# A change to a kernel

A Trainium2 kernel in raw Bass. Each change is traced through the code before it is run; then its result is given, and at the end why.

## The inputs

From the reference program:

~~~python
kernel_name = 'mk_flamingo_gated_d2_seqx_r4_d79ab9'
~~~

The reference program's inputs, by name, type and shape:

~~~text
x: float32 [16, 256, 256]
ctx_1024: float32 [16, 77, 256]
mask_Bx1xSxS2_if1: int32 [16, 1, 256, 77]
mask_1x1xSxS2_ik0: int32 [1, 1, 256, 77]
g_xattn: float32 [2]
g_ffn: float32 [2]
L0_xattn_Wq: float32 [256, 256]
L0_xattn_Wk: float32 [256, 256]
L0_xattn_Wv: float32 [256, 256]
L0_xattn_Wo: float32 [256, 256]
L0_xattn_bo: float32 [256]
L0_ffn_gate_w: float32 [8, 256]
L0_ffn_gate_up_w: float32 [8, 2048, 256]
L0_ffn_down_w: float32 [8, 256, 1024]
L1_xattn_wq_w: float32 [256, 256]
L1_xattn_wq_b: float32 [256]
L1_xattn_wk_w: float32 [256, 256]
L1_xattn_wk_b: float32 [256]
L1_xattn_wv_w: float32 [256, 256]
L1_xattn_wv_b: float32 [256]
L1_xattn_wo_w: float32 [256, 256]
L1_xattn_wo_b: float32 [256]
L1_ffn_w_freq_real: float32 [256, 256]
L1_ffn_w_freq_imag: float32 [256, 256]
L1_ffn_bias: float32 [256]
~~~

## The kernel

This version passes the check below. Parts that the changes do not touch are left out, as marked.

~~~python
from contextlib import ExitStack
import numpy as np
import concourse.bass as bass
from concourse import mybir
F32 = mybir.dt.float32
F16 = mybir.dt.float16
BF16 = mybir.dt.bfloat16
I32 = mybir.dt.int32
U32 = mybir.dt.uint32
ALU = mybir.AluOpType
ACT = mybir.ActivationFunctionType
AX = mybir.AxisListType.X
P = 128
NB, S, D = 16, 256, 256
S2 = 77
H, DH = 16, 16
KC = D // P
QT = S // P
HC = H // KC
E, F = 8, 1024
FC = F // P
TILES = 2 * NB + 3 * E
CAP = NB * S + S
# ... lines 24 to 27 left out
ROOT = 0.25
MROW = 96
MK = MROW + H
GP = 2 * H // 4
ROWS = HC * S2
CHUNKS = (0, P, 2 * P, 3 * P, ROWS - P)
NCH = len(CHUNKS)
GS = KC * NCH // 2
NW = 8
PASSES = ((0, 0), (0, 1), (1, 0))
POOL_LOW = ()
# ... lines 39 to 44 stand in the diff
         ("v0", "v1", "k00", "k10", "v2", "v3", "k01", "k11", "v4", "v5", "v6", "v7", "k02", "k12"))
NU = len(UNITS[0])
LOW_PIECES = ((0, 1, 1, 1, 1, 1, 1, 0), (0, 1, 1, 1, 1, 1, 1, 0))
C_ID, C_UT, C_ONE, C_SEL, C_IOTA, C_BASE, C_MH = 0, 128, 256, 384, 392, 400, 408
C_END = C_MH + H * S2
# ... lines 50 to 60 left out
class Batch:
    def __init__(self, layer, i, half, par):
        self.i, self.par = i, par
# ... lines 64 to 66 left out
        self.layer, self._half = layer, half
    def after(self, k):
        up = (self.par + k) // 2
        return Batch(self.layer, self.i + k, self._half + up, (self.par + k) % 2)
def at(layer, i):
    return Batch(layer, i, i // 2, i % 2)
# ... lines 73 to 84 left out
class Chain:
    def __init__(self, eng, sem, per, i, wait=None):
        self.eng, self.sem, self.per, self.i, self.k = eng, sem, per, i, 0
        self.wait = wait or type(eng).wait_ge
    def link(self, ins):
        self.k += 1
        assert self.k <= self.per, self.sem
        ins.then_inc(self.sem, 1)
        self.wait(self.eng, self.sem, self.i * self.per + self.k)
    def end(self):
        assert self.k == self.per, (self.k, self.per)
def build(nc, a, out):
# ... lines 97 to 100 left out
    x1_d = nc.dram_tensor("x1_scratch", (NB * S, D), F32, kind="Internal").ap()
    xs_d = nc.dram_tensor("expert_in", (E * CAP, D), F32, kind="Internal").ap()
    ys_d = nc.dram_tensor("expert_out", (TILES * S, D), F32, kind="Internal").ap()
    def rows(dram, start):
        return dram[bass.ds(start, S), :].rearrange("(p t) d -> p t d", t=QT)
# ... lines 106 to 108 left out
    with ExitStack() as ctx:
        def sb(name, shape, dt):
            return ctx.enter_context(nc.sbuf_tensor(name, shape, dt))
        def sem(name):
            return ctx.enter_context(nc.semaphore(name))
        bank = [ctx.enter_context(nc.psum_tensor(f"bank{i}", [P, 512], F32)) for i in range(8)]
        b_t, b_proj, b_small = bank[0], bank[1], bank[2]
        b_s, b_top, b_pv = bank[3:5], bank[5], bank[6:8]
        b_f = bank[3:6]
        cst = sb("cst", [P, C_END], F32)
        ident = cst[:, C_ID:C_ID + P]
        identb = sb("identb", [P, P], BF16)
        utb = sb("utb", [P, P], BF16)
# ... lines 122 to 128 stand in the diff
        we_flat = sb("we", [P, 2, 3 * 2 * 2048], F16)
        we = we_flat[:].rearrange("p b (k i n) -> p b k i n", k=3, i=2)
# ... lines 131 to 158 left out
        qT = sb("qT", [P, 2, 2, KC, S], F16)
        vall = sb("vall", [S2, NB, 2, H, DH], F16)
        kbd = sb("kbd", [P, 2, 2, KC, HC, S2], F16)
        vbd = sb("vbd", [P, 2, KC, 2, NPC, DH + 1], F16)
        places = sb("places", [S2, NPC, P], F16)
        mrhs = sb("mrhs", [MK, S], BF16)
# ... lines 165 to 171 left out
        h2T = sb("h2T", [P, KC, S], F32)
        ob = sb("ob", [P, 2, QT, D], F32)
        wg = sb("wg", [P, KC, E], F32)
        lg = sb("lg", [P, QT, E], F32)
# ... lines 176 to 179 left out
        pick = sb("pick", [P, QT, E], BF16)
        carry = sb("carry", [P, E], F32)
        rank = sb("rank", [P, QT, E], F32)
# ... lines 183 to 202 left out
        tbl = sb("tbl", [1, 2 * E + 1], I32)
        zeros = sb("zeros", [P, QT, D], F32)
# ... lines 205 to 208 left out
        xs = tiles[:, 0:512].rearrange("p (t n) -> p t n", t=QT)
        ysb = tiles[:, 512:1024].rearrange("p (t n) -> p t n", t=QT)
        xT = tiles[:, 1024:1536].bitcast(F16).rearrange("p (i c n) -> p i c n", i=2, c=KC)
        ge = tiles[:, 1536:2048].rearrange("p (b n) -> p b n", b=2)
        a32 = tiles[:, 2048:2560].rearrange("p (b n) -> p b n", b=2)
        act16 = tiles[:, 2560:3584].bitcast(F16).rearrange("p (b i n) -> p b i n", b=4, i=2)
# ... lines 215 to 219 left out
        s.consts_in = sem("consts_in")
# ... lines 221 to 223 left out
        s.mask_heads_in = sem("mask_heads_in")
        s.mask_heads = sem("mask_heads")
        s.bulk_product = sem("bulk_product")
        s.bulk_high = sem("bulk_high")
        s.bulk_low = sem("bulk_low")
        s.attention_weights_in = sem("attention_weights_in")
        s.late_weights_in = sem("late_weights_in")
        s.fourier_in = sem("fourier_in")
# ... lines 232 to 251 left out
        s.normed_high = sem("normed_high")
        s.queries = sem("queries")
        s.queries_high = sem("queries_high")
        s.queries_low = sem("queries_low")
# ... lines 256 to 260 left out
        s.top_scores = sem("top_scores")
        s.maxima = sem("maxima")
        s.mask_turned = sem("mask_turned")
        s.mask_ready = sem("mask_ready")
# ... lines 265 to 268 left out
        s.weighted_values = sem("weighted_values")
# ... lines 270 to 273 left out
        s.row_update = sem("row_update")
# ... lines 275 to 279 left out
        s.normed_after_high = sem("normed_after_high")
        s.table_zeroed = sem("table_zeroed")
        s.logits = sem("logits")
        s.picked = sem("picked")
        s.prefix = sem("prefix")
        s.placed = sem("placed")
        s.scattered_even = sem("scattered_even")
        s.scattered_odd = sem("scattered_odd")
        s.fourier_out = sem("fourier_out")
        s.final_rows = sem("final_rows")
        s.final_stored_even = sem("final_stored_even")
# ... lines 291 to 293 left out
        s.route_step = sem("route_step")
# ... lines 295 to 301 left out
        s.root_step = sem("root_step")
        s.root_after_step = sem("root_after_step")
# ... lines 304 to 309 stand in the diff
        s.first_rows_in = sem("first_rows_in")
# ... lines 311 to 313 left out
        s.expert_weights = sem("expert_weights")
        s.first_high = sem("first_high")
        s.tile_turned = sem("tile_turned")
        s.tile_in = sem("tile_in")
# ... lines 318 to 321 left out
        s.product = sem("product")
        s.activation = sem("activation")
        s.down = sem("down")
        s.expert_rows = sem("expert_rows")
        s.expert_rows_stored = sem("expert_rows_stored")
        s.credits_given = sem("credits_given")
        s.count_step = sem("count_step")
        used = []
        def wait_apart(eng, which, value):
            eng.wait_ge(which, value)
            if not isinstance(value, int):
                used.append(1)
                n = 2 + len(used) % 128
                if eng is nc.vector:
                    eng.memset(cell[0:1, n:n + 1], 0.0)
                else:
                    eng.tensor_tensor(cell[0:1, n:n + 1], cell[0:1, 1:2], cell[0:1, 1:2], ALU.add)
        s_scat = (s.scattered_even, s.scattered_odd)
# ... lines 340 to 343 left out
        s_x1st = (s.update_stored_even, s.update_stored_odd)
# ... lines 345 to 348 left out
        def a_place(g):
            return b_top[:, 0:4 * S2] if g % 2 == 0 else b_small[:, 0:4 * S2]
        def pad(eng, first, end):
# ... lines 352 to 360 stand in the diff
                return src[:, 0:n1 - n0], kall[:, 0, m, n0:n1], kall[:, 1, m, n0:n1]
            b0 = 2 * int(name[1])
            return (src[0:S2].rearrange("p (b h d) -> p b h d", b=2, h=H),
# ... lines 364 to 368 left out
        def weights_low(eng, b, g):
            if eng is nc.gpsimd:
                wait_apart(eng, s.weights, b.n * GS + g + 1)
# ... lines 372 to 377 left out
        def _(sp):
            def load(b):
                src = (x_d, x1_d)[b.layer]
# ... lines 381 to 407 left out
            def base(b):
# ... lines 409 to 413 left out
                src = rows(x_d, b.i * S) if b.layer == 0 else xin[:, b.par]
                sp.dma_start(xb[:, b.par], src).then_inc(s_base[b.par], 16)
            def spread(b):
                if not (isinstance(b.n, int) and b.n < 2):
                    sp.wait_ge(s.scores, GS * (b.n - 1))
# ... lines 419 to 422 left out
            def clear(b):
                n = TILES * S // NB
                dst = ys_d[bass.ds(b.i * n, n), :].rearrange("(p t) d -> p t d", p=P)
# ... lines 426 to 431 stand in the diff
                    spread(b.after(1))
                if tail:
                    keep(b.after(-1))
# ... lines 435 to 441 left out
            def keep(b):
                sp.wait_ge(s.row_update, b.n + 1)
                sp.dma_start(rows(x1_d, b.i * S), x1[:, b.par]).then_inc(s_x1st[b.par], 16)
            base(at(0, 0))
            sp.wait_ge(s.pool_setup, 5)
            sp.wait_ge(s.bulk_low, 2)
# ... lines 448 to 470 stand in the diff
            def step1(b, front, tail, pre, ld):
                if front:
                    spread(b.after(1))
                if front:
                    base(b.after(1))
                if ld:
                    if not tail:
                        sp.wait_ge(s.normed, NB + 2)
                    sp.wait_ge(s_base[(b.par + 1) % 2], 16 * (b.after(1).half + 1))
# ... lines 480 to 500 left out
        def _(pool):
            def fetch(expert, part, stage):
                if part < 2:
                    src = a["guT"][bass.ds(expert * D + part * P, P), :]
                    dst = wes[stage]
                else:
                    src = a["dnT"][bass.ds(expert * F, F), :].rearrange("(c p) n -> p c n", p=P)
                    dst = wes[stage].rearrange("p (c n) -> p c n", c=FC)
                pool.dma_start(dst, src).then_inc(s_win[part], 16)
# ... lines 510 to 519 left out
            def scatter(b, t):
                if t == 0:
                    wait_apart(pool, s.placed, b.i + 1)
                    if isinstance(b.i, int) and b.i == 0:
                        pool.wait_ge(s.short_zeroed, 16 * E)
                for k in range(2):
                    pool.indirect_dma_start(
                        out=xs_d, out_offset=bass.IndirectOffsetOnAxis(
                            ap=slot[:, b.par, 2 * t + k:2 * t + k + 1], axis=0),
                        in_=h2[:, b.par, t], in_offset=None).then_inc(s_scat[b.par], 16)
# ... lines 530 to 538 left out
            def step(b, front, tail, pre, ld):
                pv = b.after(-1)
                if b.layer == 0 and isinstance(b.i, int) and b.i in (14, 15):
# ... lines 542 to 549 stand in the diff
                    root(b.after(2))
# ... lines 551 to 557 stand in the diff
            pool.memset(bm[:], 0.0).then_inc(s.pool_setup, 1)
            pool.dma_start(gates[:], a["gates"].partition_broadcast(P)).then_inc(s.small_inputs_in, 16)
            for k, name in enumerate(BIASES):
# ... lines 561 to 563 left out
            pool.memset(kbd[:], 0.0).then_inc(s.pool_setup, 1)
# ... lines 565 to 567 left out
            fetch(0, 0, 0)
            for e in range(E):
# ... lines 570 to 585 stand in the diff
                    fetch(e, part, part)
            pool.wait_ge(s.tiles_counted, 1)
            tend = pool.value_load(tbl[0:1, E:E + 1], min_val=1, max_val=TILES)
            wait_apart(pool, s.expert_rows_stored, (tend + 1) * 16)
# ... lines 590 to 597 left out
        def _(act):
# ... lines 599 to 602 left out
            def h_norm(b):
                act.wait_ge(s.query_scale, b.n + 1)
                if not (isinstance(b.n, int) and b.n < 1):
                    act.wait_ge(s.normed_turned, b.n)
                for t in range(QT):
                    ins = act.activation(h[:, t], xin[:, b.par, t], ACT.Identity,
                                         bias=nq[:, t:t + 1], scale=rq[:, t:t + 1])
                ins.then_inc(s.normed, 1)
# ... lines 611 to 724 left out
            act.activation(brow16[:, 0], brow32, ACT.Copy, scale=SCALE).then_inc(s.act_setup, 1)
# ... lines 726 to 740 stand in the diff
                               ACT.Copy).then_inc(s.fourier_read, 1)
# ... lines 742 to 746 left out
            def x_hi(g):
                act.wait_ge(s.tile_turned, g + 2)
                act.activation(xT[:, 0], b_t[:].rearrange("p (c n) -> p c n", c=KC),
                               ACT.Copy).then_inc(s.tile_high, 1)
            act.wait_ge(s.credits_given, 1)
            act.wait_ge(s.table_zeroed, 16 * NB)
            def next_high(e, par, k):
                part, half = k // 2, k % 2
# ... lines 755 to 814 left out
        def _(dve):
# ... lines 816 to 821 left out
            def combine(b):
# ... lines 823 to 827 left out
                for k in range(2):
                    for t in range(QT):
                        ins = dve.scalar_tensor_tensor(
# ... lines 831 to 842 left out
            def mask_flags(b):
                dve.wait_ge(s_xin[b.par], 32 * (b.half + 1))
                if not (isinstance(b.n, int) and b.n < 1):
                    dve.wait_ge(s.mask_step, 4 * b.n)
                ch = Chain(dve, s.mask_step, 4, b.n)
                ch.link(dve.tensor_scalar(eqf[:], mraw[:, b.par], 0, None, ALU.is_equal))
                ch.link(dve.tensor_reduce(full[:], eqf[:], AX, ALU.min))
                dve.tensor_scalar(nbig[:], full[:], BIG, -BIG, ALU.mult, ALU.add)
                ch.link(dve.tensor_scalar(nf[:], full[:], -1.0, 1.0, ALU.mult, ALU.add))
# ... lines 852 to 857 left out
            def pre_norm(b, first=False):
                ch = Chain(dve, s.norm_step, 1, b.n)
                dve.wait_ge(s.root, b.n + 1)
                if not first:
                    dve.wait_ge(s.normed, b.n)
                ch.link(dve.tensor_tensor(rq[:], rstd[:, 0], nf[:], ALU.mult))
                dve.scalar_tensor_tensor(nq[:], mv[:, 0, :, 0], -1.0, rq[:],
                                         ALU.mult, ALU.mult).then_inc(s.query_scale, 1)
# ... lines 866 to 882 left out
            def normalise(b):
# ... lines 884 to 890 left out
                for t in range(QT):
                    ins = dve.tensor_tensor(att[:, t].rearrange("p (h d) -> p h d", h=H), o[t][:, :, 0:DH],
                                            rden[:, t].unsqueeze(2).to_broadcast([P, H, DH]), ALU.mult)
                ins.then_inc(s.attended, 1)
            def residual(b):
                dve.wait_ge(s.attention_out, b.n + 1)
                dve.wait_ge(s_base[b.par], 16 * (b.half + 1))
                if b.layer == 0:
                    if not (isinstance(b.i, int) and b.i < 2):
                        dve.wait_ge(s_x1st[b.par], b.own * 16)
                gate = tgs[:, b.layer:b.layer + 1]
                dve.scalar_tensor_tensor(x1[:, b.par], b_proj[:].rearrange("p (t n) -> p t n", t=QT), gate,
                                         xb[:, b.par], ALU.mult, ALU.add).then_inc(s.row_update, 1)
                dve.wait_ge(s.row_update, b.n + 1)
                stats(1, x1, s.variance_after, b, b.par)
            def renorm(b):
                dve.wait_ge(s.root_after, b.n + 1)
                dve.scalar_tensor_tensor(nr[:], mv[:, 1, :, 0], -1.0, rstd[:, 1],
                                         ALU.mult, ALU.mult).then_inc(s.after_shift, 1)
# ... lines 910 to 916 stand in the diff
                ch.link(dve.max_index(topi[:, 1], top[:, 1], lg[:, 1]))
                dve.tensor_tensor(gap[:, bass.ds(b.i, 1)].rearrange("p o t -> p (o t)"),
                                  top[:, :, 1], top[:, :, 0], ALU.subtract)
                ch.link(dve.tensor_copy(topf[:], topi[:]))
                for k in range(2):
                    ins = dve.tensor_tensor(oh[:, :, k],
                                            cst[:, C_IOTA:C_IOTA + E].unsqueeze(1).to_broadcast([P, QT, E]),
                                            topf[:, :, k:k + 1].to_broadcast([P, QT, E]), ALU.is_equal)
                ch.link(ins)
                dve.tensor_tensor(pick[:], oh[:, :, 0], oh[:, :, 1], ALU.add).then_inc(s.picked, 1)
                ch.end()
# ... lines 928 to 936 stand in the diff
                ch.link(dve.tensor_reduce(slotf[:], sel2[:], AX, ALU.add))
                if not (isinstance(b.i, int) and b.i < 2):
                    dve.wait_ge(s_scat[b.par], b.own * 64)
                ch.link(dve.tensor_copy(slot[:, b.par], slotf[:].rearrange("p t k -> p (t k)")))
                dve.tensor_copy(slots[:, bass.ds(b.i, 1)].rearrange("p o k -> p (o k)"),
                                slot[:, b.par]).then_inc(s.placed, 1)
                ch.end()
            def recall(b):
                if not (isinstance(b.i, int) and b.i < 2):
                    dve.wait_ge(s_gat[b.par], b.own * 64)
                place = slots[:, bass.ds(b.i, 1)].rearrange("p o k -> p (o k)")
                dve.tensor_copy(slot[:, b.par], place).then_inc(s.places_recalled, 1)
            def finish(b):
                dve.wait_ge(s.fourier_out, b.i + 1)
                if not (isinstance(b.i, int) and b.i < 2):
                    dve.wait_ge(s_ost[b.par], b.own * 16)
                dve.scalar_tensor_tensor(ob[:, b.par], b_proj[:].rearrange("p (t n) -> p t n", t=QT),
                                         tgs[:, 3:4], x1[:, b.par],
                                         ALU.mult, ALU.add).then_inc(s.final_rows, 1)
            def q_low(b):
                low(qT[:, b.par, 1], qT[:, b.par, 0], b_proj, s.queries_low, s.queries_high, b.n, INV)
            def step(b, front, tail, pre, ld):
                nx, pv = b.after(1), b.after(-1)
                if ld and b.layer == 1:
                    recall(b.after(3))
                if pre and b.layer == 0:
                    mask_flags(b.after(2))
                w_low(b, 0)
                if tail:
# ... lines 966 to 971 stand in the diff
                    pre_stats(b.after(2))
                if front:
                    q_low(nx)
# ... lines 975 to 983 left out
                if front:
                    maxima(nx, 5)
                w_low(b, 4)
# ... lines 987 to 1000 stand in the diff
                    if b.layer == 0:
                        mask_rows(b.after(2))
                if b.layer == 0 and isinstance(b.i, int) and b.i == 0:
# ... lines 1004 to 1010 left out
                if b.layer == 0 and isinstance(b.i, int) and b.i >= 13:
                    part = b.i - 13
# ... lines 1013 to 1025 stand in the diff
                                  ALU.subtract).then_inc(s.dve_setup, 1)
            def weights_rest(k, count):
                dve.wait_ge(s.act_setup, count)
                dve.scalar_tensor_tensor(wat[:, k, 1].rearrange("p c n -> p (c n)"), wst[:, k], SCALE,
                                         wat[:, k, 0].rearrange("p c n -> p (c n)"),
# ... lines 1031 to 1036 stand in the diff
            bulk_low(0, 1)
            pre_norm(at(0, 0), True)
            dve.wait_ge(s.pool_setup, 4)
# ... lines 1040 to 1045 stand in the diff
            for n in range(5, 8):
                bulk_low(0, n)
            for n in range(4):
# ... lines 1049 to 1064 stand in the diff
            ch = Chain(dve, s.count_step, 19, 0)
            ch.link(dve.tensor_tensor(ntf[:], carry[:], cst[:, C_BASE:C_BASE + E], ALU.subtract))
            ch.link(dve.tensor_scalar(nti[:], ntf[:], float(S - 1), None, ALU.add))
            ch.link(dve.tensor_scalar(nti2[:], nti[:], 8, None, ALU.logical_shift_right))
            ch.link(dve.tensor_scalar(ntf[:], nti2[:], 3.0, None, ALU.max))
            ch.link(dve.memset(tsf[:], 0.0))
            ch.link(dve.memset(eqf[:, 0, 0:E], 1.0))
            ch.link(dve.tensor_tensor_scan(tsf[:, 1:E + 1], eqf[:, 0, 0:E], ntf[:], 0.0,
# ... lines 1073 to 1078 stand in the diff
            past = h[:].rearrange("p t n -> p (t n)")[:, 0:n * (E - 1)].rearrange("p (n e) -> p n e", n=n)
            ch.link(dve.tensor_tensor(past, slotx[:].unsqueeze(2).to_broadcast([P, n, E - 1]),
                                      cst[:, C_BASE + 1:C_BASE + E].unsqueeze(1).to_broadcast([P, n, E - 1]),
# ... lines 1082 to 1090 left out
            ch.link(dve.tensor_scalar(wone[:], wexp[:], 1.0, None, ALU.add))
            ch.link(dve.reciprocal(wone[:], wone[:]))
# ... lines 1093 to 1104 stand in the diff
                                  ALU.subtract).then_inc(s.tile_low, 1)
            def next_low(e, par, k):
                part, quarter = k // 4, k % 4
# ... lines 1108 to 1110 left out
                ins = dve.scalar_tensor_tensor(we[:, par, part, 1, n], wes[part][:, n], SCALE,
                                               we[:, par, part, 0, n], ALU.mult, ALU.subtract)
                if quarter == 3:
                    ins.then_inc(s.expert_weights, 1)
# ... lines 1115 to 1177 left out
        def _(pe):
# ... lines 1179 to 1187 left out
            def t_h2(b):
                pe.wait_ge(s.normed_after, b.n + 1)
                turn(b_t, h2[:, b.par]).then_inc(s.normed_after_turned, 1)
# ... lines 1191 to 1201 left out
            def bulk(layer, n):
# ... lines 1203 to 1207 left out
                if name[0] == "k":
# ... lines 1209 to 1213 left out
                    for k, (c, i, j) in enumerate(terms):
                        last = pe.matmul(dst, wat[:, 4 * layer + 1, i, c, m * P:(m + 1) * P],
                                         ctxs[:, j, c, n0:n1], start=k == 0 and not layer, stop=k == 5)
                else:
                    for t in range(2):
                        keys = slice((2 * int(name[1]) + t) * S2, (2 * int(name[1]) + t + 1) * S2)
                        if layer:
                            pe.matmul(dst[:, t], oneb[:, 0:S2], brows[:, B_VALUE], start=True, stop=False)
                        for k, (c, i, j) in enumerate(terms):
                            last = pe.matmul(dst[:, t], ctxs[:, i, c, keys],
                                             wat[:, 4 * layer + 2, j, c], start=k == 0 and not layer, stop=k == 5)
                last.then_inc(s.bulk_product, 1)
            def top_scores(b, g):
                t, q = g // 4, g % 4
                dst = a_place(g)
                if g == 0:
                    pe.wait_ge(s.queries_high, b.n + 1)
                    pe.wait_ge(s_kbd[b.par], 16 * HC * (b.half + 1))
                    if not (isinstance(b.n, int) and b.n < 1):
                        pe.wait_ge(s.mask_ready, b.n)
# ... lines 1234 to 1239 left out
            def t_mask(b):
                pe.wait_ge(s.maxima, GP * (b.n + 1))
                for t in range(QT):
                    last = pe.transpose(b_top[0:MK, 384 + 64 * t:384 + 64 * (t + 1)].bitcast(BF16),
# ... lines 1244 to 1263 stand in the diff
                    last = pe.matmul(b_t[:, n * 2 * DH:(n + 1) * 2 * DH], places[:, n],
                                     vall[:, bass.ds(b.i, 1), :, c * HC + hh], start=True, stop=True)
                last.then_inc(s.values_turned, 1)
            def values(b, g):
                if g == 0:
# ... lines 1269 to 1274 stand in the diff
                                  start=True, stop=False)
                if 2 * g <= NCH < 2 * g + 2:
                    pe.wait_ge(s.values_spread, KC * b.n + 2)
                pe.wait_ge(*low_done(b, g))
                for j in range(2):
# ... lines 1280 to 1283 left out
                    for t in range(QT):
                        dst = b_pv[t][:, head * (DH + 1):(head + n1 - n0) * (DH + 1)]
                        for n, (vi, pi) in enumerate(PASSES):
                            last = pe.matmul(dst, pr[:, g, pi, j * S + t * P:j * S + (t + 1) * P],
# ... lines 1288 to 1290 left out
            def t_att(b):
                pe.wait_ge(s.attended, b.n + 1)
                turn(b_t, att).then_inc(s.attended_turned, 1)
            def token_major(lhs, weight, row, done):
                for t in range(QT):
                    pe.matmul(b_proj[:, t * D:(t + 1) * D], oneb[:], brows[:, row], start=True, stop=False)
                    for c in range(KC):
                        last = pe.matmul(b_proj[:, t * D:(t + 1) * D], lhs[:, c, t * P:(t + 1) * P],
                                         weight[:, c], start=False, stop=c == KC - 1)
                last.then_inc(done, 1)
            def proj_o(b):
                pe.wait_ge(s.attended_high, b.n + 1)
# ... lines 1303 to 1319 stand in the diff
                if tail:
                    pe.wait_ge(s.values_spread, KC * b.n + 2)
# ... lines 1322 to 1332 stand in the diff
                    t_h(nx)
                scores(b, 2)
                scores(b, 3)
                if front:
                    if tail:
                        pe.wait_ge(s.row_update, pv.n + 1)
                    proj_q(nx)
                scores(b, 4)
                if front:
                    spread(nx, 0)
                    top_scores(nx, 0)
                    top_scores(nx, 1)
# ... lines 1345 to 1350 left out
                if tail:
                    if front:
                        pe.wait_ge(s.values_spread, KC * nx.n + 1)
                    t_h2(pv)
                if front:
                    top_scores(nx, 4)
                    top_scores(nx, 5)
# ... lines 1358 to 1368 stand in the diff
                values(b, 3)
                if front:
                    top_scores(nx, 7)
                    if not tail:
                        pe.wait_ge(s.values_spread, KC * nx.n + 1)
                    spread(nx, 1)
# ... lines 1375 to 1387 stand in the diff
            proj_q(b0)
            bulk(0, 5)
            pe.wait_ge(s.bulk_low, 3)
# ... lines 1391 to 1400 left out
            t_mask(b0)
# ... lines 1402 to 1424 stand in the diff
                    last = pe.matmul(b_f[2][:, m * D:(m + 1) * D], afT[:, w, c, m * P:(m + 1) * P],
                                     dft[:, (0, 2)[w], c], start=n == 0, stop=n == 3)
            last.then_inc(s.fourier_product, 1)
            pe.wait_ge(s.tiles_counted, 1)
            pe.wait_ge(s.credits_given, 1)
            def t_x(g):
                pe.wait_ge(s.tile_in, g * 16 + 16)
                turn(b_t, xs).then_inc(s.tile_turned, 1)
            gate_up = we
            def up(par, g, fc):
                pe.wait_ge(s.product, g * FC + ((fc + 6) if fc >= 3 else (7, 8, 6)[fc]))
                for half in range(2):
                    col = half * F + fc * P
                    high = [(c, i, 0) for c in range(KC) for i in range(2)]
                    for n, (c, i, j) in enumerate(high + [(c, 0, 1) for c in range(KC)]):
                        if fc == 0 and half == 0 and n == len(high):
                            pe.wait_ge(s.tile_low, g + 1)
                        last = pe.matmul(bank[1 + fc % 3][:, half * S:(half + 1) * S],
# ... lines 1443 to 1445 left out
            def down(par, g, fc):
                if fc == 0:
                    pe.wait_ge(s.expert_rows, g * 2 + 2)
                for n, (i, j) in enumerate(PASSES):
                    if n != 1:
                        pe.wait_ge(s.activation, g * (2 * FC) + (2 * fc + 1 + i))
                    for t in range(QT):
                        last = pe.matmul(bank[4 + t][:, 0:D], act16[:, fc % 4, i, t * P:(t + 1) * P],
# ... lines 1454 to 1478 left out
            for t in range(QT):
                last = pe.transpose(b_top[0:2, 384 + 64 * t:384 + 64 * (t + 1)].bitcast(BF16),
                                    nfb[:, t], identb[:])
            last.then_inc(s.unmasked_turned, 1)
# ... lines 1483 to 1487 left out
            spread(b1, 0)
# ... lines 1489 to 1495 stand in the diff
            steps(pe, 1, step)
            last1 = at(1, 15)
            t_att(last1)
            pe.wait_ge(s.final_rows, NB - 1)
            proj_o(last1)
            t_h2(last1)
            pe.wait_ge(s.normed_after_high, 2 * NB)
# ... lines 1503 to 1550 left out
    for name, value in laid.items():
        value = np.ascontiguousarray(value)
# ... lines 1553 to 1559 left out
~~~

## The check

Each version is built for the chip and then run in the instruction-level simulator with its race detector on. The run must end, and the outputs must be finite and agree with the reference within bounds. A version can fail by a data race, a semaphore race, a deadlock, NaN or inf, wrong values, a read of memory that it has not written, or a refusal by the build. The simulator fills memory that was never written with NaN and refuses most reads of bytes that still belong to an earlier tile.

## Change 1, to the kernel above

~~~diff
--- before.py
+++ after.py
@@ -39,6 +39,7 @@
 WHOLE = (0, 3, 4, 7)
 BIASES = ("bo0", "bo1", "fb", "bv", "bq", "bk")
 B_OUT, B_FOURIER, B_VALUE, B_QUERY, B_KEY = (0, 1), 2, 3, 4, 5
+C_LOGIT, C_RANK = 320, 336
 KEYS = NB * S2
 KEY_BLOCK = 512
 UNITS = (("k00", "k10", "v0", "k01", "k11", "v1", "v2", "v3", "k02", "k12", "v4", "v5", "v6", "v7"),
@@ -122,7 +123,7 @@
         oneb = sb("oneb", [P, P], BF16)
         mhead = sb("mhead", [MK, H, S2], BF16)
         mhalf = sb("mhalf", [P, QT], F32)
-        cell = sb("cell", [1, 130], F32)
+        cell = sb("cell", [1, 136], F32)
         gates = sb("gates", [P, 4], F32)
         tg = sb("tg", [P, 4], F32)
         tgs = sb("tgs", [P, 4], F32)
@@ -304,6 +305,7 @@
         s.combine_step = sem("combine_step")
         s.places_recalled = sem("places_recalled")
         s.padding_zeroed = sem("padding_zeroed")
+        s.first_padded = sem("first_padded")
         s.short_zeroed = sem("short_zeroed")
         s.tiles_counted = sem("tiles_counted")
         s.gap_exponential = sem("gap_exponential")
@@ -352,9 +354,12 @@
             with eng.Fori(first, end) as e:
                 row = eng.value_load(tbl[0:1, bass.ds(e + (E + 1), 1)], min_val=0, max_val=E * CAP - S)
                 eng.dma_start(rows(xs_d, row), zeros[:]).then_inc(s.padding_zeroed, 16)
+        def pad_first(eng):
+            row = eng.value_load(tbl[0:1, E + 1:E + 2], min_val=0, max_val=E * CAP - S)
+            eng.dma_start(rows(xs_d, row), zeros[:]).then_inc(s.first_padded, 16)
         def bulk_at(layer, n):
             name = UNITS[layer][n]
-            src = bank[((3, 4, 6, 7), (6, 7, 3, 2))[layer][n % 4]]
+            src = bank[((6, 7, 3, 4), (6, 7, 3, 2))[layer][n % 4]]
             if name[0] == "k":
                 m, n0 = int(name[1]), KEY_BLOCK * int(name[2])
                 n1 = min(KEYS, n0 + KEY_BLOCK)
@@ -426,6 +431,7 @@
                 sp.dma_start(dst, zeros[:, 0:1].to_broadcast([P, n // P, D])).then_inc(s.table_zeroed, 16)
             def step0(b, front, tail, pre, ld):
                 if isinstance(b.i, int) and b.i == 1:
+                    sp.wait_ge(s.bulk_low, NU)
                     sp.wait_ge(s.dve_setup, 6)
                     sp.dma_start(brows[0:2], brow16).then_inc(s.bias_rows_in, 16)
                 if front:
@@ -448,23 +454,26 @@
             spread(at(0, 0))
             sp.wait_ge(s.normed, 1)
             load(at(0, 2))
-            sp.wait_ge(s.bulk_low, NU)
             steps(sp, 0, step0)
             keep(at(0, 15))
-            for k in range(2):
-                sp.wait_ge(s_x1st[k], 16 * (NB // 2))
-            sp.wait_ge(s.tiles_counted, 1)
-            pad(sp, E // 2, E)
-            for k in range(2):
-                sp.wait_ge(s_scat[k], 64 * (NB // 2))
-            sp.wait_ge(s.padding_zeroed, 16 * E)
-            with sp.Fori(0, E) as e:
+            def tile_rows(e):
                 t0 = sp.value_load(tbl[0:1, bass.ds(e, 1)], min_val=0, max_val=TILES)
                 t1 = sp.value_load(tbl[0:1, bass.ds(e + 1, 1)], min_val=1, max_val=TILES)
                 with sp.Fori(t0, t1) as g:
                     sp.wait_ge(s.tile_turned, g + 1)
                     row = tile_row(e, g, t0)
                     sp.dma_start(xs, rows(xs_d, row)).then_inc(s.tile_in, 16)
+            sp.wait_ge(s.tiles_counted, 1)
+            pad_first(sp)
+            for k in range(2):
+                sp.wait_ge(s_scat[k], 64 * (NB // 2))
+            sp.wait_ge(s.first_padded, 16)
+            tile_rows(0)
+            sp.wait_ge(s.padding_zeroed, 16 * (E - 1))
+            with sp.Fori(1, E) as e:
+                tile_rows(e)
+            for k in range(2):
+                sp.wait_ge(s_x1st[k], 16 * (NB // 2))
             tend = sp.value_load(tbl[0:1, E:E + 1], min_val=1, max_val=TILES)
             sp.wait_ge(s.tile_turned, tend + 1)
             sp.dma_start(xs, rows(xs_d, 0)).then_inc(s.tile_in, 16)
@@ -542,8 +551,6 @@
                     pool.wait_ge(s.expert_weights, b.i - 13)
                     fetch(0, b.i - 13, 0)
                 late = b.layer == 0 and not (isinstance(b.i, int) and b.i < 2)
-                if late:
-                    scatter(b.after(-2), 0)
                 if tail:
                     ln_root(1, s.root_after, s.variance_after, pv)
                 if pre:
@@ -551,7 +558,8 @@
                 if ld and b.layer == 1:
                     gather(b.after(3))
                 if late:
-                    scatter(b.after(-2), 1)
+                    for t in range(QT):
+                        scatter(b.after(-2), t)
             pool.memset(cell[0:1, 1:2], 0.0).then_inc(s.pool_setup, 1)
             pool.memset(mhalf[:], -0.5).then_inc(s.pool_setup, 1)
             pool.memset(zeros[:], 0.0).then_inc(s.pool_setup, 1)
@@ -570,16 +578,19 @@
                 short = xs_d[e * CAP + S:e * CAP + 3 * S, :].rearrange("(p t) d -> p t d", p=P)
                 pool.dma_start(short, zeros[:, 0:1].to_broadcast([P, 2 * QT, D])).then_inc(s.short_zeroed, 16)
             steps(pool, 0, step)
+            pool.wait_ge(s.expert_weights, 3)
+            pool.wait_ge(s.weighted_values, GS * NB)
+            for part in range(2):
+                fetch(1, part, part)
             ln_root(1, s.root_after, s.variance_after, at(0, 15))
             for i in (14, 15):
                 for t in range(QT):
                     scatter(at(0, i), t)
-            pool.wait_ge(s.expert_weights, 3)
-            pool.wait_ge(s.weighted_values, GS * NB)
-            for part in range(2):
-                fetch(1, part, part)
             pool.wait_ge(s.fourier_product, 3)
+            pool.wait_ge(s.tile_in, 16)
             fetch(1, 2, 2)
+            pool.wait_ge(s.tile_in, 32)
+            pad(pool, 1, E)
             with pool.Fori(2, E) as e:
                 for part in range(3):
                     pool.wait_ge(s.expert_weights, e * 3 - 3 + (part + 1))
@@ -726,15 +737,13 @@
             for n in range(8, 12):
                 bulk_high(0, n)
             m_out(at(0, 0))
+            h_norm(at(0, 1))
             bulk_high(0, 12)
             bulk_high(0, 13)
-            h_norm(at(0, 1))
             steps(act, 0, step)
             a_hi(at(0, 15))
             h2_norm(at(0, 15))
             tail_out(at(0, 15))
-            act.wait_ge(s.tiles_counted, 1)
-            pad(act, 0, E // 2)
             for k in range(2):
                 act.wait_ge(s.fourier_product, k + 1)
                 act.activation(afT[:, k], b_f[k][:].rearrange("p (c n) -> p c n", c=KC),
@@ -910,7 +919,8 @@
             def route(b):
                 ch = Chain(dve, s.route_step, 5, b.i, wait_apart)
                 dve.wait_ge(s.logits, b.i + 1)
-                ch.link(dve.tensor_copy(lg[:], b_proj[:, 0:QT * E].rearrange("p (t e) -> p t e", t=QT)))
+                ch.link(dve.tensor_copy(lg[:], b_small[:, C_LOGIT:C_LOGIT + QT * E].rearrange(
+                    "p (t e) -> p t e", t=QT)))
                 dve.max(top[:, 0], lg[:, 0])
                 ch.link(dve.max(top[:, 1], lg[:, 1]))
                 dve.max_index(topi[:, 0], top[:, 0], lg[:, 0])
@@ -928,9 +938,10 @@
             def place(b):
                 ch = Chain(dve, s.place_step, 4, b.i)
                 dve.wait_ge(s.prefix, b.i + 1)
-                ch.link(dve.tensor_tensor(rank[:], b_proj[:, 16:32].rearrange("p (t e) -> p t e", t=QT),
+                ch.link(dve.tensor_tensor(rank[:], b_small[:, C_RANK:C_RANK + QT * E].rearrange(
+                    "p (t e) -> p t e", t=QT),
                                           carry[:].unsqueeze(1).to_broadcast([P, QT, E]), ALU.add))
-                dve.tensor_tensor(carry[:], carry[:], b_proj[:, 32:40], ALU.add)
+                dve.tensor_tensor(carry[:], carry[:], b_small[:, C_RANK + QT * E:C_RANK + 3 * E], ALU.add)
                 for k in range(2):
                     ins = dve.tensor_tensor(sel2[:, :, k], oh[:, :, k], rank[:], ALU.mult)
                 ch.link(ins)
@@ -966,6 +977,8 @@
                     residual(pv)
                 w_low(b, 1)
                 w_low(b, 2)
+                if b.layer == 0 and not (isinstance(b.i, int) and b.i < 2):
+                    place(b.after(-2))
                 if tail:
                     renorm(pv)
                 if pre:
@@ -987,14 +1000,11 @@
                 if front:
                     maxima(nx, 6)
                     maxima(nx, 7)
-                if tail:
-                    if b.layer == 0:
-                        route(pv)
-                    else:
-                        finish(pv)
+                if tail and b.layer == 1:
+                    finish(pv)
                 normalise(b)
                 if tail and b.layer == 0:
-                    place(pv)
+                    route(pv)
                 if ld and b.layer == 1:
                     combine(b.after(3))
                 if pre:
@@ -1013,13 +1023,8 @@
                     dve.wait_ge(s.first_high, part + 1)
                     dve.scalar_tensor_tensor(we[:, 0, part, 1], wes[0], SCALE, we[:, 0, part, 0],
                                              ALU.mult, ALU.subtract).then_inc(s.expert_weights, 1)
-            dve.wait_ge(s.consts_in, 16)
             dve.memset(brows[:], 0.0)
             dve.memset(nfT[:], 0.0)
-            dve.tensor_copy(identb[:], ident)
-            dve.tensor_copy(utb[:], cst[:, C_UT:C_UT + P])
-            dve.tensor_copy(oneb[:], cst[:, C_ONE:C_ONE + P])
-            dve.tensor_copy(carry[:], cst[:, C_BASE:C_BASE + E]).then_inc(s.consts_in, 1)
             for c in range(KC):
                 dve.wait_ge(s.act_setup, c + 1)
                 dve.tensor_tensor(ctxs[:, 1, c], ctx32[:, c], ctxs[:, 0, c],
@@ -1031,6 +1036,11 @@
                                          ALU.mult, ALU.subtract).then_inc(s.dve_setup, 1)
             for k in (1, 2):
                 weights_rest(k, k + 2)
+            dve.wait_ge(s.consts_in, 16)
+            dve.tensor_copy(identb[:], ident)
+            dve.tensor_copy(utb[:], cst[:, C_UT:C_UT + P])
+            dve.tensor_copy(oneb[:], cst[:, C_ONE:C_ONE + P])
+            dve.tensor_copy(carry[:], cst[:, C_BASE:C_BASE + E]).then_inc(s.consts_in, 1)
             pre_stats(at(0, 0))
             mask_flags(at(0, 0))
             bulk_low(0, 0)
@@ -1040,6 +1050,9 @@
             mask_rows(at(0, 0), True)
             bulk_low(0, 2)
             pre_stats(at(0, 1))
+            dve.wait_ge(s.mask_heads_in, 16)
+            dve.tensor_copy(mhead[:], cst[0:MK, C_MH:C_END].rearrange(
+                "p (h k) -> p h k", h=H)).then_inc(s.mask_heads, 1)
             bulk_low(0, 3)
             bulk_low(0, 4)
             q_low(at(0, 0))
@@ -1049,16 +1062,14 @@
                 maxima(at(0, 0), 2 * n)
                 maxima(at(0, 0), 2 * n + 1)
                 bulk_low(0, 8 + n)
-            dve.wait_ge(s.mask_heads_in, 16)
-            dve.tensor_copy(mhead[:], cst[0:MK, C_MH:C_END].rearrange(
-                "p (h k) -> p h k", h=H)).then_inc(s.mask_heads, 1)
+            mask_flags(at(0, 1))
+            pre_norm(at(0, 1))
             bulk_low(0, 12)
             bulk_low(0, 13)
-            mask_flags(at(0, 1))
-            pre_norm(at(0, 1))
             mask_rows(at(0, 1))
             steps(dve, 0, step)
             residual(at(0, 15))
+            place(at(0, 14))
             renorm(at(0, 15))
             route(at(0, 15))
             place(at(0, 15))
@@ -1073,6 +1084,10 @@
                                            ALU.mult, ALU.add))
             ch.link(dve.tensor_copy(tbl[0:1, 0:E + 1], tsf[0:1]))
             dve.tensor_copy(tbl[0:1, E + 1:2 * E + 1], carry[0:1, :]).then_inc(s.tiles_counted, 1)
+            for k, (credit, value) in enumerate((
+                    (s.product, FC), (s.down, FC), (s.tile_turned, 1), (s.expert_rows_stored, 16),
+                    (s.expert_rows, 2), (s.credits_given, 1))):
+                dve.memset(cell[0:1, 130 + k:131 + k], 0.0).then_inc(credit, value)
             ch.link(dve.tensor_scalar(shift[:], ntf[:], float(S), -float(CAP), ALU.mult, ALU.add))
             ch.link(dve.tensor_copy(slotx[:], slots[:].rearrange("p b k -> p (b k)")))
             n = NB * QT * 2
@@ -1093,12 +1108,6 @@
             ch.link(dve.tensor_scalar(wtok[:, :, :, 0], wone[:], tg[:, 2:3], None, ALU.mult))
             dve.tensor_tensor(wtok[:, :, :, 1], wtok[:, :, :, 0], wexp[:],
                               ALU.mult).then_inc(s.token_weights, 1)
-            dve.memset(ge[:, 0, 0:1], 0.0).then_inc(s.product, FC)
-            dve.memset(a32[:, 0, 0:1], 0.0).then_inc(s.down, FC)
-            dve.memset(xs[:, 0, 0:1], 0.0).then_inc(s.tile_turned, 1)
-            dve.memset(ysb[:, 0, 0:1], 0.0).then_inc(s.expert_rows_stored, 16)
-            dve.memset(xT[:, 0, 0, 0:1], 0.0).then_inc(s.expert_rows, 2)
-            dve.memset(act16[:, 0, 0, 0:1], 0.0).then_inc(s.credits_given, 1)
             def x_low(g):
                 dve.wait_ge(s.tile_high, g + 1)
                 dve.tensor_tensor(xT[:, 1], b_t[:].rearrange("p (c n) -> p c n", c=KC), xT[:, 0],
@@ -1244,20 +1253,28 @@
                                         bm[:, t], identb[:])
                 last.then_inc(s.mask_turned, 1)
             def scores(b, g):
+                def keys(j):
+                    c, start = (2 * g + j) // NCH, CHUNKS[(2 * g + j) % NCH]
+                    for n, (ki, qi) in enumerate(PASSES):
+                        pe.matmul(b_s[(b.par + g) % 2][:, j * S:(j + 1) * S],
+                                  kbd[:, b.par, ki, c].rearrange("p h k -> p (h k)")[:, start:start + P],
+                                  qT[:, b.par, qi, c], start=n == 0, stop=False)
+                def masked(j):
+                    c, start = (2 * g + j) // NCH, CHUNKS[(2 * g + j) % NCH]
+                    return pe.matmul(b_s[(b.par + g) % 2][:, j * S:(j + 1) * S],
+                                     mhead[:].rearrange("p h k -> p (h k)")[
+                                         :, c * ROWS + start:c * ROWS + start + P],
+                                     mrhs[:], start=False, stop=True)
                 if g == 0:
-                    pe.wait_ge(s.mask_ready, b.n + 1)
                     pe.wait_ge(s.queries_low, b.n + 1)
                     pe.wait_ge(s_kbd[b.par], 16 * HC * (b.half + 1))
                 if g >= 2:
                     pe.wait_ge(s.weights, b.n * GS + (g - 1))
                 for j in range(2):
-                    c, start = (2 * g + j) // NCH, CHUNKS[(2 * g + j) % NCH]
-                    dst = b_s[(b.par + g) % 2][:, j * S:(j + 1) * S]
-                    for n, (ki, qi) in enumerate(PASSES):
-                        pe.matmul(dst, kbd[:, b.par, ki, c].rearrange("p h k -> p (h k)")[:, start:start + P],
-                                  qT[:, b.par, qi, c], start=n == 0, stop=False)
-                    last = pe.matmul(dst, mhead[:].rearrange("p h k -> p (h k)")[
-                        :, c * ROWS + start:c * ROWS + start + P], mrhs[:], start=False, stop=True)
+                    keys(j)
+                    if g == 0 and j == 0:
+                        pe.wait_ge(s.mask_ready, b.n + 1)
+                    last = masked(j)
                 last.then_inc(s.scores, 1)
             def spread(b, c):
                 for n, (j, hh, r0, k0, size) in enumerate(PIECES):
@@ -1269,6 +1286,8 @@
                     if not (isinstance(b.n, int) and b.n < 1):
                         pe.wait_ge(s.attended, b.n)
                     pe.wait_ge(s.values_spread, KC * b.n + 1)
+                    if isinstance(b.i, int) and b.i == 0:
+                        pe.wait_ge(s.bulk_low, NU * (b.layer + 1))
                     flat = zeros[:].rearrange("p t n -> p (t n)")[:, P:P + H * (DH + 1)].bitcast(F16)
                     for t in range(QT):
                         pe.matmul(b_pv[t][:, 0:H * (DH + 1)], flat[:, 0:P], flat[:, 0:H * (DH + 1)],
@@ -1303,17 +1322,21 @@
                 token_major(aT, wfull(4 * b.layer + 3), B_OUT[b.layer], s.attention_out)
             def logits(b):
                 for t in range(QT):
+                    dst = b_small[:, C_LOGIT + t * E:C_LOGIT + (t + 1) * E]
                     for c in range(KC):
-                        last = pe.matmul(b_proj[:, t * E:(t + 1) * E], h2T[:, c, t * P:(t + 1) * P],
+                        last = pe.matmul(dst, h2T[:, c, t * P:(t + 1) * P],
                                          wg[:, c], start=c == 0, stop=c == KC - 1)
                 last.then_inc(s.logits, 1)
             def prefix(b):
                 pe.wait_ge(s.picked, b.i + 1)
-                pe.matmul(b_proj[:, 16:24], utb[:], pick[:, 0], start=True, stop=True)
-                pe.matmul(b_proj[:, 24:32], utb[:], pick[:, 1], start=True, stop=False)
-                pe.matmul(b_proj[:, 24:32], oneb[:], pick[:, 0], start=False, stop=True)
-                pe.matmul(b_proj[:, 32:40], oneb[:], pick[:, 0], start=True, stop=False)
-                pe.matmul(b_proj[:, 32:40], oneb[:], pick[:, 1], start=False, stop=True).then_inc(s.prefix, 1)
+                if not (isinstance(b.i, int) and b.i < 1):
+                    pe.wait_ge(s.placed, b.i)
+                first, second, total = (b_small[:, C_RANK + k * E:C_RANK + (k + 1) * E] for k in range(3))
+                pe.matmul(first, utb[:], pick[:, 0], start=True, stop=True)
+                pe.matmul(second, utb[:], pick[:, 1], start=True, stop=False)
+                pe.matmul(second, oneb[:], pick[:, 0], start=False, stop=True)
+                pe.matmul(total, oneb[:], pick[:, 0], start=True, stop=False)
+                pe.matmul(total, oneb[:], pick[:, 1], start=False, stop=True).then_inc(s.prefix, 1)
             def step(b, front, tail, pre, ld):
                 nx, pv = b.after(1), b.after(-1)
                 scores(b, 0)
@@ -1322,11 +1345,13 @@
                     t_att(pv)
                 scores(b, 1)
                 if tail:
-                    if not (isinstance(pv.i, int) and pv.i < 1):
-                        pe.wait_ge(s.final_rows if b.layer else s.placed, pv.i)
+                    if b.layer == 1 and not (isinstance(pv.i, int) and pv.i < 1):
+                        pe.wait_ge(s.final_rows, pv.i)
                     if b.layer == 0 and isinstance(b.i, int) and b.i == 1:
                         pe.wait_ge(s.bias_rows_in, 16)
                     proj_o(pv)
+                if b.layer == 0 and not (isinstance(b.i, int) and b.i < 2):
+                    prefix(b.after(-2))
                 if front:
                     if not tail:
                         pe.wait_ge(s.values_spread, KC * b.n + 2)
@@ -1358,11 +1383,11 @@
                 values(b, 2)
                 if tail:
                     pe.wait_ge(s.normed_after_high, pv.n + 1)
-                    if front:
-                        pe.wait_ge(s.queries_low, nx.n + 1)
                     if b.layer == 0:
                         logits(pv)
                     else:
+                        if front:
+                            pe.wait_ge(s.queries_low, nx.n + 1)
                         token_major(h2T, mf, B_FOURIER, s.fourier_out)
                 if front:
                     top_scores(nx, 6)
@@ -1375,13 +1400,11 @@
                 values(b, 4)
                 if front:
                     t_mask(nx)
-                if tail and b.layer == 0:
-                    prefix(pv)
-            pe.wait_ge(s.consts_in, 17)
             pe.wait_ge(s.dve_setup, 4)
             b0 = at(0, 0)
             for n in range(3):
                 bulk(0, n)
+            pe.wait_ge(s.consts_in, 17)
             t_h(b0)
             bulk(0, 3)
             bulk(0, 4)
@@ -1402,23 +1425,26 @@
             bulk(0, 12)
             bulk(0, 13)
             pe.wait_ge(s.mask_heads, 1)
-            pe.wait_ge(s.bulk_low, NU)
+            pe.wait_ge(s.bulk_low, NU - 2)
             steps(pe, 0, step)
             last0 = at(0, 15)
-            t_att(last0)
-            pe.wait_ge(s.placed, NB - 1)
-            proj_o(last0)
-            t_h2(last0)
-            pe.wait_ge(s.normed_after_high, NB)
-            logits(last0)
-            prefix(last0)
-            pe.wait_ge(s.fourier_in, 16 * 5)
-            for k, terms in enumerate((((0, 0), (1, 1)), ((1, 0), (0, 2)))):
+            def fourier(k):
+                terms = (((0, 0), (1, 1)), ((1, 0), (0, 2)))[k]
                 for m in range(KC):
                     for n, (c, w, f) in enumerate([(c, w, f) for c in range(KC) for w, f in terms]):
                         last = pe.matmul(b_f[k][:, m * D:(m + 1) * D], wf[:, w, c, m * P:(m + 1) * P],
                                          dft[:, f, c], start=n == 0, stop=n == 3)
                 last.then_inc(s.fourier_product, 1)
+            t_att(last0)
+            proj_o(last0)
+            prefix(at(0, 14))
+            pe.wait_ge(s.fourier_in, 16 * 5)
+            fourier(0)
+            t_h2(last0)
+            pe.wait_ge(s.normed_after_high, NB)
+            logits(last0)
+            prefix(last0)
+            fourier(1)
             pe.wait_ge(s.fourier_read, 2)
             for m in range(KC):
                 for n, (c, w) in enumerate([(c, w) for c in range(KC) for w in range(2)]):
@@ -1489,7 +1515,7 @@
             bulk(1, 13)
             pe.wait_ge(s.values_spread, KC * NB + 1)
             spread(b1, 1)
-            pe.wait_ge(s.bulk_low, 2 * NU)
+            pe.wait_ge(s.bulk_low, 2 * NU - 2)
             for g in range(GP):
                 top_scores(b1, g)
             t_mask(b1)
~~~

### Trace

1. Hunks in order.
- C_LOGIT 320 and C_RANK 336 are new; `cell` grows to 136; `first_padded` and `pad_first` are new; the layer 0 bulk banks become (6,7,3,4).
- SP: the `bulk_low` NU wait moves to step 1. Expert 0 is padded and read first, and the `s_x1st` waits move behind the tiles.
- Pool: both scatters go last in a step, weight fetches move earlier, and `pad(pool, 1, E)` replaces the halves padded by SP and ACT.
- ACT: `h_norm(at(0, 1))` moves up and the pad goes.
- DVE: logits and ranks are read from bank 2; `place` trails by two batches; constants, `mhead`, `mask_flags` and `pre_norm` move. Credits land in `cell[130:136]`, earlier than before.
- PE: the mask wait is split, values gain a bulk wait, logits and prefix write bank 2, prefix is delayed, the Fourier work is split, and the bulk waits become NU-2 and 2*NU-2.

2. Column ranges in bank 2. `a_place` for odd g covers 0:308. Logits cover 320:336 and ranks 336:352, with the total at 352:360, from `C_RANK + QT*E` = 352 to `C_RANK + 3*E` = 360. No byte overlaps and everything is below 512. Each prefix group runs start to stop before the next opens, so a cleared written-bit harms no open group.

3. Bulk banks. NU is 14. Units 12 and 13 have n%4 = 0 and 1, so both layers use banks 6 and 7. Scores use banks 3 and 4, whose last units are 10 and 11, covered by `bulk_low` 12. In layer 1, unit 11 uses bank 2, covered by 26 before `top_scores`. Banks 6 and 7 are next used in `values`, which waits 14 or 28. The layer 0 units 12 and 13 are v6 and v7, batches 12 to 15, so batch 0 does not need them. The layer 1 units k02 and k12 are keys from 1024, batch 13 onward.

4. SP in step 0 without the NU wait. `spread` of batch 1 needs keys 77:154, from k00 and k10, and `bulk_low` 2 was already waited. Step 1 waits for all 14. Whether another buffer moved in step 0 shares bytes with bulk sources is in left-out lines.

5. The delayed route pipeline. Step 1 does logits(0) and route(0). In step 2 PE does prefix(0) after `picked` 1, and DVE does place(0), then route(1). Step 8 does prefix(6) after `picked` 7 and `placed` 6, place(6), then route(7). Step 15 does place(13) and route(14); the tail does place(14), route(15), place(15). `oh` is overwritten by route(7) only after place(6); `pick` is overwritten after `prefix` was waited by that place. Carry advances in batch order.

6. Could this order lock up? prefix(6) needs route(6), which DVE runs in step 7 on logits(6) of PE step 7. place(6) needs prefix(6), which PE issues before scores 2. `w_low` 2 before it needs later scores, which do not need place. Pool's scatter(6) waits `placed` 7 after its root work. `place` waits for scatter(b-4), issued two steps before. No cycle appears.

7. Projection bank. The `placed` wait before `proj_o` is gone, but place no longer reads bank 1. `scores(b, 0)` waits `queries_low` b.n+1, so q_low has read the bank, and `proj_q` waits `row_update`. In layer 1 the `queries_low` wait remains for the Fourier product.

8. Are bank 2 accesses ordered across engines? route(pv) is ordered: the next prefix waits `picked`, and top scores come later. logits(pv) against place(b-2) is ordered: place precedes renorm(pv), which feeds h2 and `normed_after_high`. Two pairs remain. DVE place(b-2) reads 336:360 while PE may write `top_scores(nx, 1)` at 0:308. DVE `maxima(nx, 5)` may read 0:308 while PE writes logits at 320:336. The printed waits give neither order; 1234-1239 are left out. The Trainium skill, PSUM page, makes different-engine accesses at one time in one bank and quadrant a collision even with disjoint columns. A checker that follows bytes sees no overlap, and one that follows banks could object.

9. Mask and prologue. The first masked matmul still follows `mask_ready`, and later ones follow it in PE order. `mrhs` is replaced only after the next `t_mask`, behind all scores. PE bulks 0 to 2 use weights and contexts covered by `dve_setup` 4; `identb` is first used in `top_scores`, behind `consts_in` 17. The layer 0 bulk does not use `oneb`. The early `mask_heads_in` wait depends on a DMA whose issue line is left out.

10. Padding. Expert 0 waits all scatters and `first_padded` 16. Tiles 0 and 1 give `tile_in` 16 and 32; every expert has at least three tiles (`ALU.max` with 3), so pool's waits are met. A third load needs `tile_turned` 3, after count 32, so no later DMA can fill it early. Pool pads seven experts, 7*16 = 112, exactly the `16 * (E - 1)` wait. The pad rows lie in other experts' CAP regions than those SP reads.

11. Weight fetches. `expert_weights` 3 is reached inside step 15 and `weighted_values` GS*NB by the last values, neither needing pool's ln_root of batch 15. fetch(1,2,2) still waits `fourier_product` 3.

12. Credits. `cell` columns 130 to 135 fit 136, while the spacer cells reach 129. Amounts match the old ones: FC, FC, 1, 16, 2, 1. Credits precede the rest of the count chain, but that chain touches no printed expert buffer; `past` uses `h`. SP's first load waits `tile_turned` 1. Aliases of `tiles` are left out.

13. Fourier split. `fourier(0)` writes bank 3 after `attended` of the last batch, so its scores were consumed. `fourier(1)` uses bank 4, and ACT reads in counter order. logits(15) follows `normed_after_high` 16, hence place(14).

14. Byte-level ordering, counters and progress close. The riskiest new access is bank 2 shared between logits or ranks and the top scores. Its bytes are closed by columns 320 and up against `a_place` ending at 308, but its bank-level order is not shown. The forecast is a pass, with a bank conflict as the main alternative.

Verdict before the run: it passes the check (chance of passing: 60 in 100).

### Result

The version failed with a data race.

~~~text
PsumBankConflict: PSUM bank conflict (core 0): DVE READ(bank2) and the earlier PE WRITE(bank2) both use PSUM bank 2, partitions 0-31, and nothing orders them: the earlier instruction is PE instruction #462 and engine DVE is only synchronized with PE instructions through #446.
Prior Instruction I-7442 :  PE Matmult out=[dt.float32@bank2_set+328:[[512, 128], [1, 8]]] in=[dt.float32@wg_set+8:[[16, 128], [1, 8]], dt.float32@h2T_set+384:[[512, 128], [1, 128]]] start_tensor_calc=False stop_tensor_calc=True tile_size=(128, 128) tile_position=(0, 0)  update:S[logits]++1
Current Instruction I-3727 : DVE TensorReduce wait:S[top_scores]>=22 out=[dt.bfloat16@bm_set+212:[[224, 128], [1, 4]]] in=[dt.float32@bank2_set:[[512, 128], [77, 4], [1, 77]]] op=AluOpType.max axis=AxisListType.X  update:S[maxima]++1
~~~

## Trying a fix

Step 8 found it: PE #462 is `logits(pv)` at column 328; the DVE reduction waiting `top_scores` 22 (2*8+6) is `maxima(nx, 5)`, synchronized only through #446. PE must wait for `maxima` GP*nx.n+6 before logits, and for `placed` before `top_scores(nx, 1)`, step 8's other pair.

~~~diff
--- before.py
+++ after.py
@@ -1367,4 +1367,6 @@
                     spread(nx, 0)
                     top_scores(nx, 0)
+                    if b.layer == 0 and not (isinstance(b.i, int) and b.i < 2):
+                        pe.wait_ge(s.placed, b.after(-2).i + 1)
                     top_scores(nx, 1)
                 values(b, 0)
@@ -1385,4 +1387,6 @@
                     pe.wait_ge(s.normed_after_high, pv.n + 1)
                     if b.layer == 0:
+                        if front:
+                            pe.wait_ge(s.maxima, GP * nx.n + 6)
                         logits(pv)
                     else:
~~~

`logits(pv)` now follows the sixth maximum, whose scores PE issued earlier, and `top_scores(nx, 1)` follows `place`, whose prefix PE issued earlier. Neither wait needs later PE work on the printed lines, and later increments follow the counted ones, so no cycle or semaphore race appears. The last step needs neither wait: it has no `top_scores(nx, 1)` and no `maxima(nx, 5)`, and `place` reaches logits through `renorm` and `normed_after_high`. The left-out DVE and ACT order, and later expert buffers not yet exercised, keep some risk. Chance of passing: 77 in 100.

The patched version passed the check.

The run confirms that the two waits remove the reported conflict and that no deadlock or later fault follows; the patched version was not run on a chip. The patch cures the fault: logits stay in bank 2, and PE gives up running `logits(pv)` beside the sixth maximum and `top_scores(nx, 1)` beside `place`. The `placed` wait closes a pair that no run reported, and it was not tested alone.

## Why change 1 failed

The check's rule is that accesses to one PSUM bank and quadrant by two engines must be ordered, whatever the columns. The PSUM page of the Trainium skill says that a TensorE write and a VectorE read of one bank × quadrant at one time collide even at disjoint columns. A chip can therefore be harmed when they overlap; no chip run shows it here. Before the change, logits and ranks lay in `b_proj`, away from the top scores.

The trace in hindsight. The tracing of step 8 holds, but it stopped short of a judgement. It named the failing pair and cited the collision rule, then added "A checker that follows bytes sees no overlap, and one that follows banks could object", which left open which kind the check is. Step 14 turned that open point into a pass.

Step 2's "No byte overlaps" settles only the data, not bank use. Step 14's "Its bytes are closed by columns 320 and up" settles no more than that. The order on PE was printed: `top_scores(nx, 5)`, `values(b, 2)`, `logits(pv)`, with no `maxima` wait printed between them.

The other pair of step 8, `place(b-2)` against `top_scores(nx, 1)`, was not reported: the run stopped in step 1, and `place` enters the steps at step 2. The patched version orders that pair with its `placed` wait; whether the left-out lines 1234-1239 order it without that wait is not shown.

To carry over. When a change moves a small PSUM result into the spare columns of a bank that another engine still accesses, see that semaphores order every cross-engine pair on that bank and quadrant, directly or through a chain of waits. Disjoint columns do not close the question.
